# A change to a kernel

A Trainium2 kernel in raw Bass. Each change is traced through the code before it is run; then its result is given, and at the end why.

## The inputs

From the reference program:

~~~python
kernel_name = 'mk_xattn_ffn_d1_seqx_r4_ae64a7'
~~~

The reference program's inputs, by name, type and shape:

~~~text
x: float32 [4, 512, 512]
ctx_1024: float32 [4, 512, 256]
L0_xattn_in_proj_w: float32 [512, 256]
L0_xattn_conv_w: float32 [512, 1, 4]
L0_xattn_conv_b: float32 [512]
L0_xattn_x_proj_w: float32 [48, 512]
L0_xattn_dt_proj_w: float32 [512, 16]
L0_xattn_dt_proj_b: float32 [512]
L0_xattn_A_log: float32 [512, 16]
L0_xattn_D: float32 [512]
L0_ffn_factors: float32 [8, 512, 512]
L0_ffn_bias: float32 [512]
~~~

## The kernel

This version passes the check below. Parts that the changes do not touch are left out, as marked.

~~~python
from contextlib import ExitStack
import concourse.bass as bass
from concourse import mybir
ALU = mybir.AluOpType
ACT = mybir.ActivationFunctionType
F32 = mybir.dt.float32
BF16 = mybir.dt.bfloat16
P = 128
BATCH, L, DM = 4, 512, 256
DI, N, TAPS, RANK = 512, 16, 4, 16
KB = DI // P
CB = DM // P
FR = 8
PAIRS = N // 2
STEPS = BATCH * KB
EPS = 1e-5
H_RING = 8
BC_ROW = 32
BIAS_ROWS = (0, 64, 96)
WARM_UP = 32
SCALE_SLOTS = (4, 5, 6, 7)
MEAN, VAR, NORM, TURN, EVAC, LAYER, FINAL = range(7)
RAW_STATS = {8: ((12, 4), (12, 6), (12, 7)), 9: ((13, 3), (13, 4), (13, 5)),
             10: ((13, 6), (13, 7), (14, 2)), 11: ((14, 3), (14, 4), (14, 5))}
RAW_LAYER = {8: (13, 4), 9: (14, -1), 10: (14, 4), 11: (15, -1)}
RAW_FINAL = {8: (13, 7), 9: (14, 3), 10: (14, 7), 11: (15, 3)}
RAW_BIAS = {8: (13, 3), 9: (14, 1), 10: (14, 4), 11: (15, 2)}
W_ORDER = ((2, 0), (2, 1), (2, 2), (3, 3), (2, 3), (3, 0), (3, 1), (3, 2))
W_STEP = (10, 10, 11, 11, 12, 13, 14, 15)
POLY_BELOW = 2.0 ** -7
RESET = 1e28
SLOWEST = -1e-25
POOL_C = (0, 2, 4)
SUM_ORDER = (1, 0, 3, 2, 5, 4, 6, 7)
C_LAG = 3
SQ_SCALE = 3.0 ** -0.5
def build(nc, x, ctxT, w_inT, channel, x_projT, dt_wT, factors, bias, out):
    bc_dram = nc.dram_tensor("bc_scratch", (BATCH, 2 * N, L), F32, kind="Internal").ap()
    with ExitStack() as ctx:
        def sb(name, shape, dt=F32):
            return ctx.enter_context(nc.sbuf_tensor(name, shape, dt))
        def ps(name, shape):
            return ctx.enter_context(nc.psum_tensor(name, shape, F32))
        def sem(name):
            return ctx.enter_context(nc.semaphore(name))
        ident = sb("ident", [P, P])
# ... lines 47 to 49 left out
        w_in = sb("w_in", [P, CB, DI])
# ... lines 51 to 55 left out
        w_x = sb("w_x", [P, KB, 2 * N + BC_ROW])
# ... lines 57 to 59 left out
        ctx_sb = sb("ctx_sb", [P, CB, L])
        x1 = sb("x1", [P, BATCH * KB * DI])
        b_rep = sb("b_rep", [P, PAIRS, 2, L])
        c_rep = sb("c_rep", [P, PAIRS, 2, L])
        dt_low = sb("dt_low", [BC_ROW + 2 * N, L])
        bc = dt_low
# ... lines 66 to 71 left out
        l_dt = sb("l_dt", [P, L])
        q_dt = sb("q_dt", [P, L])
        dt = sb("dt", [P, 2, L])
        dtu = sb("dtu", [P, 2, L])
# ... lines 76 to 81 left out
        bias_row = xn
# ... lines 83 to 87 left out
        eps_col, sq_col, below_col, above_col = (cols[:, i:i + 1] for i in range(4))
        dA = ps("dA", [P, 2, 2, L])
        y = ps("y", [P, L])
        work0 = ps("work0", [P, L])
        work1 = ps("work1", [P, L])
        work2 = ps("work2", [P, L])
        w_x_landed, w_dt_landed, bias_landed, ch_landed = (
            sem(f"{n}_landed") for n in ("w_x", "w_dt", "bias", "ch"))
        w_in_landed = [sem(f"w_in_landed{c}") for c in range(CB)]
        first_ctx_landed = [sem(f"first_ctx_landed{c}") for c in range(CB)]
        ctx_landed = sem("ctx_landed")
        x_landed = sem("x_landed")
        ident_zero = sem("ident_zero")
        ident_ready = sem("ident_ready")
# ... lines 102 to 113 left out
        conv = sem("conv")
        u_done = sem("u_done")
        mulb_first = sem("mulb_first")
# ... lines 117 to 119 left out
        bc_evac = sem("bc_evac")
        dtl_evac = sem("dtl_evac")
        bc_stored = sem("bc_stored")
        b_landed = [sem(f"b_landed{j}") for j in range(PAIRS)]
        c_landed = [sem(f"c_landed{j}") for j in range(PAIRS)]
        d_mm, d_relu, d_abs, d_exp, d_sq, d_far, d_ln, d_poly, d_log, d_dt, d_dtu = (
            sem(f"d_{n}") for n in ("mm", "relu", "abs", "exp", "sq", "far", "ln", "poly", "log", "dt", "dtu"))
        y_init = sem("y_init")
        exp_done = sem("exp_done")
        mulb = sem("mulb")
# ... lines 130 to 152 left out
        def x1_block(b, k):
            return x1[:, bass.ds(b * (KB * DI) + k * DI, DI)]
        first_banks = [work0, work1, work2, y]
        z_bank = [work2[:], work1[:], dA[:, 0, 0, :], dA[:, 0, 1, :]]
        conv_order = [(n, i) for m in (0, 2) for i in range(1, TAPS) for n in (m, m + 1)]
        conv_order += [(n, i) for n in range(KB, STEPS) for i in range(1, TAPS)]
        def conv_count(n, i=TAPS - 1):
            return conv_order.index((n, i)) + 1
        def blocks_at(part, s, at):
            early = {t: ((t + KB, 4), (t + KB, 6), (t + KB, 7), (t + KB + 1, 0), (t + KB + 1, 4),
                         (t + KB + 2, -1), (t + KB + 2, 2)) for t in range(2 * KB)}
            if part <= NORM:
                early.update(RAW_STATS)
            return [t for t, parts in early.items() if parts[part] == (s, at)]
        def turned_by(s):
            return sum(at <= s for at in W_STEP)
        def w_at(s):
            return [w for w, at in zip(W_ORDER, W_STEP) if at == s]
        def rows_T(b, k):
            return x1_block(0, k) if b == 2 else acc[:, k, :]
        def on_pool(p):
            return p % PAIRS in POOL_C
        def pool_products(p):
            return sum(on_pool(q) for q in range(p + 1))
        def dve_products(p):
            return p + 1 - pool_products(p)
        def wait_product(eng, p):
            if on_pool(p):
                eng.wait_ge(pmulc, pool_products(p))
            else:
                eng.wait_ge(mulc, dve_products(p))
        def sums_to_free(p):
            return p // PAIRS * PAIRS + SUM_ORDER.index(p % PAIRS) + 1
        def dt_bank(n):
            return y if n == 0 else work2
        def x1_columns(b, k):
            return x1[:, bass.ds(b * (KB * DI), KB * DI)].rearrange("p (t d) -> p t d", t=KB)[:, :, k * P:(k + 1) * P]
        block = ctx.enter_context(nc.Block())
        @block.sync
        def _(sp):
            for c in range(CB):
                sp.dma_start(ctx_sb[:, c, :], ctxT[c * P:(c + 1) * P, 0, :]).then_inc(first_ctx_landed[c], 16)
                sp.dma_start(w_in[:, c, :], w_inT[c * P:(c + 1) * P, :]).then_inc(w_in_landed[c], 16)
            sp.dma_start(chan[:], channel.rearrange("(k p) t -> p k t", p=P)).then_inc(ch_landed, 16)
            sp.wait_ge(pads_ready, 1)
            for row in BIAS_ROWS:
                sp.dma_start(bias_row[row:row + 1, :], bias).then_inc(bias_landed, 16)
            sp.dma_start(w_x[:], x_projT.rearrange("(k p) e -> p k e", p=P)).then_inc(w_x_landed, 16)
            sp.dma_start(w_dt[0:RANK + 1, :], dt_wT).then_inc(w_dt_landed, 16)
            def load_x(b):
                if b > 0:
                    sp.wait_ge(x_landed, b * 16)
                sp.dma_start(x1[:, b * KB * DI:(b + 1) * KB * DI].rearrange("p (t d) -> p t d", t=KB),
                             x[b].rearrange("(t p) d -> p t d", p=P)).then_inc(x_landed, 16)
            load_x(0)
            sp.wait_ge(in_mm, KB)
            sp.dma_start(ctx_sb[:], ctxT[:, 1, :].rearrange("(c p) l -> p c l", p=P)).then_inc(ctx_landed, 16)
            load_x(1)
            def spread_bc(b):
                sp.wait_ge(bc_evac, b + 1)
                sp.dma_start(bc_dram[bass.ds(b, 1)].rearrange("b n l -> (b n) l"),
                             bc[BC_ROW:BC_ROW + 2 * N, :]).then_inc(bc_stored, 16)
                sp.wait_ge(bc_stored, (b + 1) * 16)
                rows = bc_dram[bass.ds(b, 1)].rearrange("b n l -> b (n l)")
                for j in range(PAIRS + 1):
                    if j < PAIRS:
                        if b > 0:
                            sp.wait_ge(mulb, b * (KB * PAIRS) - PAIRS + j + 1)
                        sp.dma_start(b_rep[:, j].rearrange("p i l -> p (i l)"),
                                     rows[:, 2 * j * L:(2 * j + 2) * L].to_broadcast([P, 2 * L])
                                     ).then_inc(b_landed[j], 16)
                    if j > 0:
                        if b > 0:
                            wait_product(sp, b * (KB * PAIRS) - PAIRS + j - 1)
                        sp.dma_start(c_rep[:, j - 1].rearrange("p i l -> p (i l)"),
                                     rows[:, (N + 2 * j - 2) * L:(N + 2 * j) * L].to_broadcast([P, 2 * L])
                                     ).then_inc(c_landed[j - 1], 16)
            def store(b, k):
                if b < BATCH - 2:
                    sp.wait_ge(t_final, b * KB + k + 1)
                elif b < BATCH - 1:
                    sp.wait_ge(r_final, k + 1)
                else:
                    sp.wait_ge(z_final, k + 1)
                sp.dma_start(out[bass.ds(b, 1), k * P:(k + 1) * P, :].rearrange("b p d -> (b p) d"),
                             x1_block(b, k)).then_inc(first_stored if b == 0 else out_stored, 16)
# ... lines 239 to 261 left out
            for k in range(KB):
                store(BATCH - 1, k)
            sp.wait_ge(first_stored, KB * 16)
            sp.wait_ge(out_stored, (STEPS - KB) * 16)
        @block.tensor
        def _(pe):
            def in_proj(bank, k, first=False):
                for c in range(CB):
                    if first:
                        pe.wait_ge(first_ctx_landed[c], 16)
                        pe.wait_ge(w_in_landed[c], 16)
                    mm = pe.matmul(bank[:], w_in[:, c, k * P:(k + 1) * P], ctx_sb[:, c, :],
                                   start=(c == 0), stop=(c == CB - 1))
                mm.then_inc(in_mm, 1)
            def x_proj(b):
                for k in range(KB):
                    if b == 0:
                        pe.wait_ge(u_done, k + 1)
                    mm = pe.matmul(work2[0:2 * N + BC_ROW, :], w_x[:, k, :], u[:, b % 2, k, :], start=(k == 0),
                                   stop=(k == KB - 1))
                mm.then_inc(x_mm, 1)
            def dt_proj(n):
                if n >= 2:
                    pe.wait_ge(d_dt, n)
                pe.matmul(dt_bank(n)[:], w_dt[0:BC_ROW, n % KB * P:(n % KB + 1) * P], dt_low[0:BC_ROW, :], start=True, stop=True
                          ).then_inc(d_mm, 1)
            def turn_y(s):
                pe.wait_ge(gated, s + 1)
                for t in range(KB):
                    tr = pe.transpose(work0[:, t * P:(t + 1) * P], yg[:, t * P:(t + 1) * P], ident[:])
                tr.then_inc(y_turned, 1)
            def turn_xn(t):
                pe.wait_ge(t_xn, t + 1)
                if t > 0:
                    pe.wait_ge(t_final, t)
                for k in range(KB):
                    tr = pe.transpose(work1[:, k * P:(k + 1) * P], xn[:, k * P:(k + 1) * P], ident[:])
                tr.then_inc(t_turned, 1)
# ... lines 300 to 307 left out
            def raw_layer(t):
                pe.wait_ge(w_evac, W_ORDER.index((2, KB - 1)) + 1)
                if t == 2 * KB:
                    pe.wait_ge(t_final, 2 * KB)
                else:
                    pe.wait_ge(r_final, t - 2 * KB)
                for k in range(KB):
                    mm = pe.matmul(work1[:], rows_T(2, k)[:, t % KB * P:(t % KB + 1) * P], fsum[:, k, :],
                                   start=(k == 0), stop=(k == KB - 1))
                mm.then_inc(r_mm, 1)
# ... lines 318 to 324 left out
            def factor_mean():
                pe.wait_ge(f_landed, FR * 16)
                pe.wait_ge(mean_w_ready, 1)
                for k in range(KB):
                    mm = pe.matmul(work1[:], mean_w[:], fsum[:, k, :], start=(k == 0), stop=(k == KB - 1))
                mm.then_inc(f_mean, 1)
            def last_layer(t):
                pe.wait_ge(t_xnT, t + 1)
                for k in range(KB):
                    pe.matmul(work1[:], xnT[:, k, :], fsum[:, k, :], start=(k == 0), stop=False)
                pe.matmul(work1[:], ones[:], bias_parts[:], start=False, stop=False)
                pe.matmul(work1[:], ident[:], x1_block(t // KB, t % KB), start=False, stop=True).then_inc(t_ffn, 1)
            def state_sum(s, j):
                wait_product(pe, s * PAIRS + j)
                for i in range(2):
                    mm = pe.matmul(y[:], ident[:], h[:, (s * PAIRS + j) % H_RING, i, :], start=False,
                                   stop=(j == SUM_ORDER[-1] and i == 1))
                mm.then_inc(summed, 1)
            def step(s):
                b, k = divmod(s, KB)
                nu = s + KB + 2
                new_batch = k == KB - 2 and b + 1 < BATCH
                for t in blocks_at(LAYER, s, -1):
                    last_layer(t)
                for t in [t for t in RAW_LAYER if RAW_LAYER[t] == (s, -1)]:
                    raw_layer(t)
                if s == KB:
                    factor_mean()
                if s > 0:
                    if turned_by(s - 1) > 0:
                        pe.wait_ge(w_evac, turned_by(s - 1))
                    pe.wait_ge(conv, conv_count(min(s + KB + 1, STEPS - 1)))
                    turn_y(s - 1)
                else:
                    pe.wait_ge(d_dt, 1)
                pe.matmul(y[:], diag_d[:, k, :], u[:, b % 2, k, :], start=True, stop=False).then_inc(y_init, 1)
                for i, j in enumerate(SUM_ORDER):
                    state_sum(s, j)
                    for t in blocks_at(TURN, s, i):
                        turn_xn(t)
                    if i in (1, 4):
                        for w in w_at(s)[i // 4:i // 4 + 1]:
                            turn_w(s, w)
                    if i == 1 and nu < STEPS:
                        pe.wait_ge(ctx_landed, nu // KB * 16)
                        if s > 0:
                            pe.wait_ge(x1_added, s)
                        else:
                            pe.wait_ge(conv, conv_count(KB))
                        in_proj(work0, nu % KB)
                    if i == 2 and not new_batch and s + 2 < STEPS:
                        dt_proj(s + 2)
                    if i == 2 and new_batch:
                        pe.wait_ge(d_dt, s + 2)
                        pe.wait_ge(u_done, s + KB + 2)
                        x_proj(b + 1)
                    for t in [t for t in RAW_LAYER if RAW_LAYER[t] == (s, i)]:
                        raw_layer(t)
                    if s == STEPS - 1 and i == 2:
                        pe.wait_ge(d_dt, STEPS)
                        z_layer(0, (0, 1))
                    if s == STEPS - 1 and i == 4:
                        pe.wait_ge(r_final, KB)
                        z_layer(1, (0, 1))
                    if s == STEPS - 1 and i == 6:
                        z_layer(0, (2,))
                        z_layer(1, (2,))
                    if i == 5 and new_batch:
                        pe.wait_ge(bc_evac, b + 2)
                        pe.wait_ge(dtl_evac, b + 2)
                        dt_proj(s + 2)
            pe.wait_ge(ones_ready, 1)
            for _ in range(WARM_UP):
                pe.matmul(y[:, 0:P], ones[:], ones[:], start=True, stop=True)
            for k in range(KB):
                in_proj(first_banks[k], k, first=(k == 0))
            pe.wait_ge(w_x_landed, 16)
            pe.wait_ge(pads_ready, 1)
            pe.wait_ge(conv, conv_count(2))
            x_proj(0)
            pe.wait_ge(w_dt_landed, 16)
            pe.wait_ge(conv, conv_count(KB - 1))
            pe.wait_ge(dtl_evac, 1)
            dt_proj(0)
            pe.wait_ge(ctx_landed, 16)
            in_proj(work0, 0)
            in_proj(work1, 1)
            pe.wait_ge(bc_evac, 1)
            dt_proj(1)
            pe.wait_ge(ident_ready, 1)
            pe.wait_ge(diag_ready, KB)
            for s in range(STEPS):
                if s == KB + 2:
# ... lines 418 to 420 left out
            z_layer(2, (0,))
            pe.wait_ge(w_evac, len(W_ORDER))
            turn_y(STEPS - 1)
            for t in range(KB):
# ... lines 425 to 431 left out
        def _(act):
            def conv_tap(bank, n):
                act.wait_ge(in_mm, n + 1)
                if n >= KB:
                    act.wait_ge(u_done, n - KB + 1)
                act.activation(acc[:, n % KB, :], bank[:], ACT.Identity, bias=cb[:, n % KB:n % KB + 1],
                               scale=cw[:, n % KB, TAPS - 1:TAPS]).then_inc(tap, 1)
            def first_silu(k):
                act.wait_ge(conv, conv_count(k))
                act.activation(u[:, 0, k, :], acc[:, k, :], ACT.Silu).then_inc(u_done, 1)
            def silu_batch(b):
                act.wait_ge(conv, conv_count(b * KB + KB - 1))
                if b >= 2:
                    act.wait_ge(y_init, (b - 1) * KB)
                    act.wait_ge(d_dtu, (b - 1) * KB)
                act.activation(u[:, b % 2], acc[:], ACT.Silu).then_inc(u_done, KB)
# ... lines 448 to 454 left out
            def minus_mean(mv, b, k, scratch, done):
                act.activation(scratch, x1_block(b, k), ACT.Copy, scale=-1.0 / DI, accum_out=mv[:, k, 0:1]
                               ).then_inc(done, 1)
            def var_sum(mv, b, k, scratch, after, n, done):
                act.wait_ge(after, n)
                act.activation(scratch, x1_block(b, k), ACT.Square, bias=mv[:, k, 0:1], accum_out=mv[:, k, 1:2]
                               ).then_inc(done, 1)
            def lnv(r, mv, ks, after, n, done, scale=1.0):
                act.wait_ge(after, n)
                act.activation(r[:, 0, ks], mv[:, ks, 1], ACT.Ln, bias=eps_col, scale=scale).then_inc(done, 1)
            def nb(r, mv, k, after, n, done):
                act.wait_ge(after, n)
                act.activation(r[:, 2, k:k + 1], mv[:, k, 0:1], ACT.Identity, scale=r[:, 1, k:k + 1]
                               ).then_inc(done, 1)
            def expv(r, ks, after, n, done):
                act.wait_ge(after, n)
                act.activation(r[:, 1, ks], r[:, 0, ks], ACT.Exp, scale=-0.5).then_inc(done, 1)
            def norm(dst, b, k, r, done):
                act.activation(dst, x1_block(b, k), ACT.Identity, bias=r[:, 2, k:k + 1],
                               scale=r[:, 1, k:k + 1]).then_inc(done, 1)
            def x_evac(b):
                act.wait_ge(x_mm, b + 1)
                if b > 0:
                    act.wait_ge(bc_stored, b * 16)
                    act.wait_ge(d_mm, b * KB)
                act.activation(bc[BC_ROW:BC_ROW + 2 * N, :], work2[BC_ROW:BC_ROW + 2 * N, :], ACT.Copy
                               ).then_inc(bc_evac, 1)
                if b > 0:
                    act.activation(dt_low[0:RANK, :], work2[0:RANK, :], ACT.Copy).then_inc(dtl_evac, 1)
            def softplus_signs(n):
                act.wait_ge(d_mm, n + 1)
                if n > 0:
                    act.wait_ge(d_dt, n)
                if n >= 2:
                    act.wait_ge(exp_done, (n - 1) * (2 * PAIRS))
                    act.wait_ge(dt_reset, n - 1)
                act.activation(dt[:, n % 2, :], dt_bank(n)[:], ACT.Relu).then_inc(d_relu, 1)
                act.wait_ge(d_relu, n + 1)
                act.activation(dt_bank(n)[:], dt_bank(n)[:], ACT.Abs).then_inc(d_abs, 1)
            def softplus_parts(n):
                act.wait_ge(d_abs, n + 1)
                act.activation(dt_bank(n)[:], dt_bank(n)[:], ACT.Exp, scale=-1.0).then_inc(d_exp, 1)
                act.wait_ge(d_exp, n + 1)
                act.activation(q_dt[:], dt_bank(n)[:], ACT.Square, scale=SQ_SCALE, bias=sq_col).then_inc(d_sq, 1)
                act.activation(l_dt[:], dt_bank(n)[:], ACT.Abs, bias=below_col).then_inc(d_far, 1)
                act.wait_ge(d_far, n + 1)
                act.activation(l_dt[:], l_dt[:], ACT.Ln, bias=above_col).then_inc(d_ln, 1)
            def w_copy(w):
                act.wait_ge(w_turned, W_ORDER.index(w) + 1)
                if w[0] == 2:
                    act.wait_ge(first_stored, KB * 16)
                else:
                    act.wait_ge(u_done, STEPS)
                act.activation(rows_T(*w), work0[:], ACT.Copy).then_inc(w_evac, 1)
            def t_xn_(t):
                act.wait_ge(t_nb, t + 1)
                norm(xn[:], t // KB, t % KB, t_r, t_xn)
            def t_xnT_(t):
                act.wait_ge(t_turned, t + 1)
                if t > 0:
                    act.wait_ge(t_ffn, t)
                act.activation(xnT[:].rearrange("p k l -> p (k l)"), work1[:], ACT.Copy).then_inc(t_xnT, 1)
            def t_final_(t):
                act.wait_ge(t_ffn, t + 1)
                act.activation(x1_block(t // KB, t % KB), work1[:], ACT.Copy).then_inc(t_final, 1)
            def decay(s, k, j, i):
                act.activation(dA[:, j % 2, i, :], dt[:, k % 2, :], ACT.Exp,
                               scale=a_neg[:, k, 2 * j + i:2 * j + i + 1]).then_inc(exp_done, 1)
            def decays(s, k, j):
                p = s * PAIRS + j
                if p >= 2 and on_pool(p - 2):
                    act.wait_ge(scanned, p - 1)
                elif p >= 2:
                    act.wait_ge(mulc, dve_products(p - 2))
                decay(s, k, j, 0)
                decay(s, k, j, 1)
            def step(s):
# ... lines 532 to 534 left out
                for j in range(PAIRS):
                    decays(s, k, j)
                    if s == KB + 1 and j in SCALE_SLOTS:
                        i = SCALE_SLOTS.index(j)
                        act.wait_ge(f_centred, i + 1)
                        act.activation(fsum[:, i, :], fsum[:, i, :], ACT.Copy, scale=FR ** -0.5).then_inc(f_scaled, 1)
                    if j == 0 and is_d:
                        softplus_signs(s + 1)
                    if j == 1 and is_d:
                        softplus_parts(s + 1)
                    if s == KB and j == 3:
                        act.wait_ge(f_mean, 1)
                        act.activation(row_b[:], work1[:], ACT.Copy).then_inc(f_mean_evac, 1)
                    for t in blocks_at(FINAL, s, j):
                        t_final_(t)
                    if j == 2 and is_g:
                        act.wait_ge(x_landed, (b + 2) * 16)
                        act.wait_ge(g_nb, b + 1)
                        minus_mean(g_mv, b + 1, k, g_scratch, g_mean)
# ... lines 554 to 601 left out
            for k in range(KB):
                first_silu(k)
            act.preload_act_table_set("natural_log_exp_and_others")
            act.activation(a_neg[:], a_log, ACT.Exp).then_inc(a_exp, 1)
            x_evac(0)
            softplus_signs(0)
            softplus_parts(0)
            conv_tap(work0, KB)
            conv_tap(work1, KB + 1)
            lnv(g_r, g_mv, slice(0, KB), g_aggr, KB, g_lnv)
            expv(g_r, slice(0, KB), g_lnv, 1, g_expv)
            act.wait_ge(a_ready, 1)
# ... lines 614 to 620 left out
        def _(dve):
            def conv_part(bank, n, i):
                if i == 1:
                    dve.wait_ge(tap, n + 1)
                else:
                    dve.wait_ge(conv, conv_count(n, i - 1))
                k = n % KB
                dve.scalar_tensor_tensor(out=acc[:, k, i:L], in0=bank[:, 0:L - i],
                                         scalar=cw[:, k, TAPS - 1 - i:TAPS - i], in1=acc[:, k, i:L],
                                         op0=ALU.mult, op1=ALU.add).then_inc(conv, 1)
            def split_bias(i, part):
                rows = slice(BIAS_ROWS[i], P)
                if part == 0:
                    if i == 0:
                        dve.wait_ge(bias_landed, 16 * len(BIAS_ROWS))
                    else:
                        dve.wait_ge(bias_rest, i)
                    dve.tensor_copy(bias_parts[rows, :], bias_row[rows, :]).then_inc(bias_split, 1)
                else:
                    dve.wait_ge(bias_split, i)
                    dve.tensor_tensor(bias_row[rows, :], bias_row[rows, :], bias_parts[rows, :], ALU.subtract
                                      ).then_inc(bias_rest, 1)
            def stats(stat, b, k, done):
                dve.bn_stats(stat[:, k, :], x1_block(b, k)).then_inc(done, 1)
            def aggr(mv, stat, k, after, n, done):
                dve.wait_ge(after, n)
                dve.bn_aggr(mv[:, k, :], stat[:, k, :]).then_inc(done, 1)
            def shift(r, mv, ks, after, n, done, sign=-1.0):
                dve.wait_ge(after, n)
                dve.scalar_tensor_tensor(out=r[:, 2, ks], in0=mv[:, ks, 0], scalar=sign, in1=r[:, 1, ks],
                                         op0=ALU.mult, op1=ALU.mult).then_inc(done, 1)
            def softplus_poly(n):
                dve.wait_ge(d_sq, n + 1)
                dve.wait_ge(d_far, n + 1)
                dve.scalar_tensor_tensor(out=dt_bank(n)[:], in0=q_dt[:], scalar=13.0 / 16.0, in1=dt_bank(n)[:],
                                         op0=ALU.add, op1=ALU.mult).then_inc(d_poly, 1)
            def softplus_sum(n):
                dve.wait_ge(d_ln, n + 1)
                dve.wait_ge(d_poly, n + 1)
                dve.tensor_tensor(dt_bank(n)[:], dt_bank(n)[:], l_dt[:], ALU.min).then_inc(d_log, 1)
                dve.wait_ge(d_log, n + 1)
                dve.tensor_tensor(dt[:, n % 2, :], dt_bank(n)[:], dt[:, n % 2, :], ALU.add).then_inc(d_dt, 1)
            def raw_final(t):
                dve.wait_ge(r_mm, t - 2 * KB + 1)
                dve.wait_ge(r_bias, t - 2 * KB + 1)
                dve.wait_ge(t_expv, t + 1)
                dve.scalar_tensor_tensor(out=x1_block(2, t % KB), in0=work1[:], scalar=t_r[:, 1, t % KB:t % KB + 1],
                                         in1=x1_block(2, t % KB), op0=ALU.mult, op1=ALU.add).then_inc(r_final, 1)
            def scan(s, j):
                dve.wait_ge(exp_done, (s * PAIRS + j) * 2 + 2)
                if s * PAIRS + j == 0:
                    dve.wait_ge(mulb_first, 1)
                else:
                    dve.wait_ge(mulb, s * PAIRS + j + 1)
                pair = h[:, (s * PAIRS + j) % H_RING].rearrange("p i l -> p (i l)")
                decay = dA[:, j % 2].rearrange("p i l -> p (i l)")
                dve.tensor_tensor_scan(pair if j in POOL_C else decay, decay, pair, 0.0, ALU.mult, ALU.add
                                       ).then_inc(scanned, 1)
            def times_c(b, s, j):
                dve.wait_ge(scanned, s * PAIRS + j + 1)
                dve.wait_ge(c_landed[j], (b + 1) * 16)
                dve.tensor_tensor(h[:, (s * PAIRS + j) % H_RING], dA[:, j % 2], c_rep[:, j], ALU.mult
                                  ).then_inc(mulc, 1)
            def gate_y(s):
                dve.wait_ge(summed, (s + 1) * PAIRS)
                dve.wait_ge(g_done, s + 1)
                if s > 0:
                    dve.wait_ge(y_turned, s)
                dve.tensor_tensor(yg[:], y[:], gate[:, s % KB, :], ALU.mult).then_inc(gated, 1)
            def add_x1(s):
                b, k = divmod(s, KB)
                dve.wait_ge(y_turned, s + 1)
                dve.wait_ge(g_done, (b + 1) * KB)
                dve.tensor_tensor(x1_columns(b, k), work0[:].rearrange("p (t d) -> p t d", t=KB),
                                  x1_columns(b, k), ALU.add).then_inc(x1_added, 1)
            def step(s):
                b, k = divmod(s, KB)
                nv = s + KB + 2
                is_c, is_d = nv < STEPS, s + 1 < STEPS
                for j in range(PAIRS):
                    scan(s, j)
                    if j == 0 and s > 0 and nv - 1 < STEPS:
                        conv_part(work0, nv - 1, 3)
                    if j == 1 and s > 0:
                        gate_y(s - 1)
                    if j == 3 and s > 0:
                        add_x1(s - 1)
                    if j == 2 and is_d:
                        softplus_poly(s + 1)
                        softplus_sum(s + 1)
                    if j == 5 and k == KB - 1 and b + 1 < BATCH:
                        shift(g_r, g_mv, slice(0, KB), g_expv, b + 2, g_nb, 1.0)
                    for t in [t for t in RAW_FINAL if RAW_FINAL[t] == (s, j)]:
                        raw_final(t)
                    if j == 6 and is_c:
                        conv_part(work0, nv, 1)
                    if j == 7 and is_c:
                        conv_part(work0, nv, 2)
                    if j not in POOL_C:
                        times_c(b, s, j)
            dve.memset(ones[:], 1.0).then_inc(ones_ready, 1)
            dve.memset(mean_w[:], 1.0 / DI).then_inc(mean_w_ready, 1)
            dve.memset(eps_col, EPS)
            dve.memset(sq_col, -0.75 * SQ_SCALE)
            dve.memset(below_col, -POLY_BELOW)
            dve.memset(above_col, 1.0 + POLY_BELOW)
            dve.memset(w_dt[:], 0.0)
            dve.memset(bias_row[:], 0.0)
            dve.memset(dt_low[:], 1.0).then_inc(pads_ready, 1)
            for i in range(2 * len(BIAS_ROWS) - 1):
                split_bias((i + 1) // 2, i % 2)
            for m in (0, 2):
                for i in range(1, TAPS):
                    for n in (m, m + 1):
                        conv_part(first_banks[n], n, i)
            dve.wait_ge(ident_ready, 1)
            dve.wait_ge(ch_landed, 16)
            for k in range(KB):
                dve.tensor_scalar(diag_d[:, k, :], ident[:], dsk[:, k:k + 1], None, ALU.mult).then_inc(diag_ready, 1)
            dve.wait_ge(x_mm, 1)
            dve.tensor_copy(dt_low[0:RANK, :], work2[0:RANK, :]).then_inc(dtl_evac, 1)
            dve.wait_ge(a_exp, 1)
            dve.tensor_scalar(a_neg[:], a_neg[:], -1.0, SLOWEST, ALU.mult, ALU.min).then_inc(a_ready, 1)
            dve.wait_ge(x_landed, 16)
            for k in range(KB):
                stats(g_stat, 0, k, g_bn)
            for k in range(KB):
                aggr(g_mv, g_stat, k, g_bn, k + 1, g_aggr)
            softplus_poly(0)
            softplus_sum(0)
            for i in range(1, TAPS):
                conv_part(work0, KB, i)
            dve.wait_ge(d_dt, 1)
            dve.wait_ge(u_done, 1)
            dve.tensor_tensor(dtu[:, 0, :], dt[:, 0, :], u[:, 0, 0, :], ALU.mult).then_inc(d_dtu, 1)
            dve.wait_ge(d_dtu, 1)
            dve.memset(dt[:, 0, 0:1], RESET).then_inc(dt_reset, 1)
            for i in range(1, TAPS):
                conv_part(work1, KB + 1, i)
            shift(g_r, g_mv, slice(0, KB), g_expv, 1, g_nb)
            dve.wait_ge(b_landed[0], 16)
            dve.tensor_tensor(h[:, 0], b_rep[:, 0], dtu[:, 0, :].unsqueeze(1).to_broadcast([P, 2, L]), ALU.mult
                              ).then_inc(mulb_first, 1)
            for s in range(STEPS):
                step(s)
            gate_y(STEPS - 1)
# ... lines 767 to 779 left out
        def _(pool):
            def dt_times_u(n, k):
                pool.wait_ge(d_dt, n + 1)
                pool.wait_ge(u_done, n + 1)
                pool.tensor_tensor(dtu[:, k % 2, :], dt[:, k % 2, :], u[:, n // KB % 2, k, :], ALU.mult).then_inc(d_dtu, 1)
                pool.wait_ge(d_dtu, n + 1)
                pool.memset(dt[:, k % 2, 0:1], RESET).then_inc(dt_reset, 1)
            def times_c(p):
                pool.wait_ge(scanned, p + 1)
                pool.wait_ge(c_landed[p % PAIRS], (p // (KB * PAIRS) + 1) * 16)
                pool.tensor_tensor(h[:, p % H_RING], h[:, p % H_RING], c_rep[:, p % PAIRS], ALU.mult
                                   ).then_inc(pmulc, 1)
# ... lines 792 to 798 left out
            def load_factor(r):
                src = factors[r].rearrange("(k p) e -> p k e", p=P)
                if r == 0:
                    pool.dma_start(fsum[:], src).then_inc(f_landed, 16)
                else:
                    pool.wait_ge(f_landed, r * 16)
                    pool.dma_start(fsum[:], src, accum_op=ALU.add).then_inc(f_landed, 16)
            def centre(k):
                pool.wait_ge(f_mean_evac, 1)
                pool.tensor_tensor(fsum[:, k, :], fsum[:, k, :], row_b[:], ALU.subtract).then_inc(f_centred, 1)
            def late_column(half):
                cols = slice(half * (L // 2), (half + 1) * (L // 2))
                pool.wait_ge(gated, STEPS)
                pool.wait_ge(w_evac, W_ORDER.index((3, KB - 1)) + 1)
                pool.tensor_tensor(acc[:, KB - 1, cols], acc[:, KB - 1, cols], yg[:, cols], ALU.add
                                   ).then_inc(z_late, 1)
            def raw_bias(t):
                pool.wait_ge(t_var, t + 1)
                pool.wait_ge(w_turned, W_ORDER.index((2, KB - 1)) + 1)
                pool.wait_ge(row_landed, 16)
                pool.tensor_tensor(x1_block(2, t % KB), x1_block(2, t % KB), row_b[:], ALU.add).then_inc(r_bias, 1)
            def with_bias(t):
                pool.wait_ge(x1_added, STEPS)
                pool.wait_ge(row_landed, 16)
                pool.tensor_tensor(h[:, t, 0, :], x1_block(BATCH - 1, t), row_b[:], ALU.add).then_inc(z_bias, 1)
            def step(s):
                b, k = divmod(s, KB)
                for j in range(PAIRS):
                    p = s * PAIRS + j
                    if j % 4 == 1 and s > 0 and 3 + 2 * (s - 1) + j // 4 < FR:
                        load_factor(3 + 2 * (s - 1) + j // 4)
                    if s == KB + 1 and j % 2 == 1:
                        centre(j // 2)
                    for t in [t for t in RAW_BIAS if RAW_BIAS[t] == (s, j)]:
                        raw_bias(t)
                    if p > 0:
                        times_b(b, s, k, j)
                    if p >= C_LAG and on_pool(p - C_LAG):
                        times_c(p - C_LAG)
                if s + 1 < STEPS:
                    dt_times_u(s + 1, (k + 1) % KB)
            pool.memset(ident[:], 0.0).then_inc(ident_zero, 1)
            pool.wait_ge(ident_zero, 1)
            pool.affine_select(out=ident[:], in_=ident[:], compare_op=ALU.not_equal, fill=1.0, base=0,
                               pattern=[[-1, P]], channel_multiplier=1).then_inc(ident_ready, 1)
            pool.wait_ge(x_landed, 16)
            for r in range(3):
                load_factor(r)
            for s in range(STEPS):
                pool.wait_ge(d_dtu, s + 1)
                step(s)
# ... lines 850 to 857 left out
def kernel(**inputs):
# ... lines 859 to 879 left out
    args = [nc.dram_tensor(n, v.shape, mybir.dt.from_np(v.dtype), kind="ExternalInput").ap()
            for n, v in arrays.items()]
    out = nc.dram_tensor("out", (BATCH, L, DI), F32, kind="ExternalOutput").ap()
# ... lines 883 to 886 left out
~~~

## The check

Each version is built for the chip and then run in the instruction-level simulator with its race detector on. The run must end, and the outputs must be finite and agree with the reference within bounds. A version can fail by a data race, a semaphore race, a deadlock, NaN or inf, wrong values, a read of memory that it has not written, or a refusal by the build. The simulator fills memory that was never written with NaN and refuses most reads of bytes that still belong to an earlier tile.

## Change 1, to the kernel above

~~~diff
--- before.py
+++ after.py
@@ -93,7 +93,9 @@
         work2 = ps("work2", [P, L])
         w_x_landed, w_dt_landed, bias_landed, ch_landed = (
             sem(f"{n}_landed") for n in ("w_x", "w_dt", "bias", "ch"))
-        w_in_landed = [sem(f"w_in_landed{c}") for c in range(CB)]
+        w_in_first = sem("w_in_first")
+        w_in_rest = sem("w_in_rest")
+        b_first = sem("b_first")
         first_ctx_landed = [sem(f"first_ctx_landed{c}") for c in range(CB)]
         ctx_landed = sem("ctx_landed")
         x_landed = sem("x_landed")
@@ -156,6 +158,9 @@
         z_bank = [work2[:], work1[:], dA[:, 0, 0, :], dA[:, 0, 1, :]]
         conv_order = [(n, i) for m in (0, 2) for i in range(1, TAPS) for n in (m, m + 1)]
         conv_order += [(n, i) for n in range(KB, STEPS) for i in range(1, TAPS)]
+        first_bc = dA[0:BC_ROW + 2 * N, 0, 0, :]
+        first_spread = [("b", 1), ("c", 1), ("b", 2), ("c", 0), ("b", 3), ("c", 3), ("b", 4), ("c", 2), ("b", 5),
+                        ("c", 5), ("b", 6), ("c", 4), ("b", 7), ("c", 6), ("c", 7), ("b", 0)]
         def conv_count(n, i=TAPS - 1):
             return conv_order.index((n, i)) + 1
         def blocks_at(part, s, at):
@@ -190,13 +195,13 @@
         block = ctx.enter_context(nc.Block())
         @block.sync
         def _(sp):
-            for c in range(CB):
-                sp.dma_start(ctx_sb[:, c, :], ctxT[c * P:(c + 1) * P, 0, :]).then_inc(first_ctx_landed[c], 16)
-                sp.dma_start(w_in[:, c, :], w_inT[c * P:(c + 1) * P, :]).then_inc(w_in_landed[c], 16)
+            w_columns = w_inT.rearrange("(c p) e -> p c e", p=P)
+            sp.dma_start(ctx_sb[:, 0, :], ctxT[0:P, 0, :]).then_inc(first_ctx_landed[0], 16)
+            sp.dma_start(w_in[:, :, 0:P], w_columns[:, :, 0:P]).then_inc(w_in_first, 16)
+            sp.dma_start(ctx_sb[:, 1, :], ctxT[P:2 * P, 0, :]).then_inc(first_ctx_landed[1], 16)
             sp.dma_start(chan[:], channel.rearrange("(k p) t -> p k t", p=P)).then_inc(ch_landed, 16)
+            sp.dma_start(w_in[:, :, P:DI], w_columns[:, :, P:DI]).then_inc(w_in_rest, 16)
             sp.wait_ge(pads_ready, 1)
-            for row in BIAS_ROWS:
-                sp.dma_start(bias_row[row:row + 1, :], bias).then_inc(bias_landed, 16)
             sp.dma_start(w_x[:], x_projT.rearrange("(k p) e -> p k e", p=P)).then_inc(w_x_landed, 16)
             sp.dma_start(w_dt[0:RANK + 1, :], dt_wT).then_inc(w_dt_landed, 16)
             def load_x(b):
@@ -205,6 +210,8 @@
                 sp.dma_start(x1[:, b * KB * DI:(b + 1) * KB * DI].rearrange("p (t d) -> p t d", t=KB),
                              x[b].rearrange("(t p) d -> p t d", p=P)).then_inc(x_landed, 16)
             load_x(0)
+            for row in BIAS_ROWS:
+                sp.dma_start(bias_row[row:row + 1, :], bias).then_inc(bias_landed, 16)
             sp.wait_ge(in_mm, KB)
             sp.dma_start(ctx_sb[:], ctxT[:, 1, :].rearrange("(c p) l -> p c l", p=P)).then_inc(ctx_landed, 16)
             load_x(1)
@@ -214,19 +221,28 @@
                              bc[BC_ROW:BC_ROW + 2 * N, :]).then_inc(bc_stored, 16)
                 sp.wait_ge(bc_stored, (b + 1) * 16)
                 rows = bc_dram[bass.ds(b, 1)].rearrange("b n l -> b (n l)")
+                def spread_b(j):
+                    sp.dma_start(b_rep[:, j].rearrange("p i l -> p (i l)"),
+                                 rows[:, 2 * j * L:(2 * j + 2) * L].to_broadcast([P, 2 * L])
+                                 ).then_inc(b_landed[j], 16)
+                def spread_c(j):
+                    sp.dma_start(c_rep[:, j].rearrange("p i l -> p (i l)"),
+                                 rows[:, (N + 2 * j) * L:(N + 2 * j + 2) * L].to_broadcast([P, 2 * L])
+                                 ).then_inc(c_landed[j], 16)
+                if b == 0:
+                    for kind, j in first_spread:
+                        if kind == "b":
+                            spread_b(j)
+                        else:
+                            spread_c(j)
+                    return
                 for j in range(PAIRS + 1):
                     if j < PAIRS:
-                        if b > 0:
-                            sp.wait_ge(mulb, b * (KB * PAIRS) - PAIRS + j + 1)
-                        sp.dma_start(b_rep[:, j].rearrange("p i l -> p (i l)"),
-                                     rows[:, 2 * j * L:(2 * j + 2) * L].to_broadcast([P, 2 * L])
-                                     ).then_inc(b_landed[j], 16)
+                        sp.wait_ge(mulb, b * (KB * PAIRS) - PAIRS + j + 1)
+                        spread_b(j)
                     if j > 0:
-                        if b > 0:
-                            wait_product(sp, b * (KB * PAIRS) - PAIRS + j - 1)
-                        sp.dma_start(c_rep[:, j - 1].rearrange("p i l -> p (i l)"),
-                                     rows[:, (N + 2 * j - 2) * L:(N + 2 * j) * L].to_broadcast([P, 2 * L])
-                                     ).then_inc(c_landed[j - 1], 16)
+                        wait_product(sp, b * (KB * PAIRS) - PAIRS + j - 1)
+                        spread_c(j - 1)
             def store(b, k):
                 if b < BATCH - 2:
                     sp.wait_ge(t_final, b * KB + k + 1)
@@ -269,7 +285,7 @@
                 for c in range(CB):
                     if first:
                         pe.wait_ge(first_ctx_landed[c], 16)
-                        pe.wait_ge(w_in_landed[c], 16)
+                        pe.wait_ge(w_in_first, 16)
                     mm = pe.matmul(bank[:], w_in[:, c, k * P:(k + 1) * P], ctx_sb[:, c, :],
                                    start=(c == 0), stop=(c == CB - 1))
                 mm.then_inc(in_mm, 1)
@@ -277,7 +293,7 @@
                 for k in range(KB):
                     if b == 0:
                         pe.wait_ge(u_done, k + 1)
-                    mm = pe.matmul(work2[0:2 * N + BC_ROW, :], w_x[:, k, :], u[:, b % 2, k, :], start=(k == 0),
+                    mm = pe.matmul(first_bc if b == 0 else work2[0:2 * N + BC_ROW, :], w_x[:, k, :], u[:, b % 2, k, :], start=(k == 0),
                                    stop=(k == KB - 1))
                 mm.then_inc(x_mm, 1)
             def dt_proj(n):
@@ -348,8 +364,6 @@
                     last_layer(t)
                 for t in [t for t in RAW_LAYER if RAW_LAYER[t] == (s, -1)]:
                     raw_layer(t)
-                if s == KB:
-                    factor_mean()
                 if s > 0:
                     if turned_by(s - 1) > 0:
                         pe.wait_ge(w_evac, turned_by(s - 1))
@@ -372,6 +386,8 @@
                         else:
                             pe.wait_ge(conv, conv_count(KB))
                         in_proj(work0, nu % KB)
+                    if s == KB and i == 2:
+                        factor_mean()
                     if i == 2 and not new_batch and s + 2 < STEPS:
                         dt_proj(s + 2)
                     if i == 2 and new_batch:
@@ -397,10 +413,11 @@
             for _ in range(WARM_UP):
                 pe.matmul(y[:, 0:P], ones[:], ones[:], start=True, stop=True)
             for k in range(KB):
+                if k == 1:
+                    pe.wait_ge(w_in_rest, 16)
                 in_proj(first_banks[k], k, first=(k == 0))
             pe.wait_ge(w_x_landed, 16)
             pe.wait_ge(pads_ready, 1)
-            pe.wait_ge(conv, conv_count(2))
             x_proj(0)
             pe.wait_ge(w_dt_landed, 16)
             pe.wait_ge(conv, conv_count(KB - 1))
@@ -408,10 +425,15 @@
             dt_proj(0)
             pe.wait_ge(ctx_landed, 16)
             in_proj(work0, 0)
+            pe.wait_ge(ident_ready, 1)
+            pe.wait_ge(bc_evac, 1)
+            for i in range(2):
+                row = BC_ROW + i
+                mm = pe.matmul(dA[:, 1, i, :], ident[0:BC_ROW + 2 * N, row:row + 1].to_broadcast([BC_ROW + 2 * N, P]),
+                               bc[:], start=True, stop=True)
+            mm.then_inc(b_first, 1)
             in_proj(work1, 1)
-            pe.wait_ge(bc_evac, 1)
             dt_proj(1)
-            pe.wait_ge(ident_ready, 1)
             pe.wait_ge(diag_ready, KB)
             for s in range(STEPS):
                 if s == KB + 2:
@@ -477,7 +499,8 @@
                 if b > 0:
                     act.wait_ge(bc_stored, b * 16)
                     act.wait_ge(d_mm, b * KB)
-                act.activation(bc[BC_ROW:BC_ROW + 2 * N, :], work2[BC_ROW:BC_ROW + 2 * N, :], ACT.Copy
+                source = first_bc if b == 0 else work2
+                act.activation(bc[BC_ROW:BC_ROW + 2 * N, :], source[BC_ROW:BC_ROW + 2 * N, :], ACT.Copy
                                ).then_inc(bc_evac, 1)
                 if b > 0:
                     act.activation(dt_low[0:RANK, :], work2[0:RANK, :], ACT.Copy).then_inc(dtl_evac, 1)
@@ -491,9 +514,14 @@
                 act.activation(dt[:, n % 2, :], dt_bank(n)[:], ACT.Relu).then_inc(d_relu, 1)
                 act.wait_ge(d_relu, n + 1)
                 act.activation(dt_bank(n)[:], dt_bank(n)[:], ACT.Abs).then_inc(d_abs, 1)
+            def first_abs():
+                act.wait_ge(d_mm, 1)
+                act.activation(q_dt[:], dt_bank(0)[:], ACT.Abs).then_inc(d_abs, 1)
+                act.wait_ge(d_relu, 1)
             def softplus_parts(n):
                 act.wait_ge(d_abs, n + 1)
-                act.activation(dt_bank(n)[:], dt_bank(n)[:], ACT.Exp, scale=-1.0).then_inc(d_exp, 1)
+                act.activation(dt_bank(n)[:], q_dt[:] if n == 0 else dt_bank(n)[:], ACT.Exp, scale=-1.0
+                               ).then_inc(d_exp, 1)
                 act.wait_ge(d_exp, n + 1)
                 act.activation(q_dt[:], dt_bank(n)[:], ACT.Square, scale=SQ_SCALE, bias=sq_col).then_inc(d_sq, 1)
                 act.activation(l_dt[:], dt_bank(n)[:], ACT.Abs, bias=below_col).then_inc(d_far, 1)
@@ -522,6 +550,11 @@
                                scale=a_neg[:, k, 2 * j + i:2 * j + i + 1]).then_inc(exp_done, 1)
             def decays(s, k, j):
                 p = s * PAIRS + j
+                if p == 0:
+                    act.wait_ge(bc_evac, 1)
+                    act.wait_ge(dtl_evac, 1)
+                if p == 1:
+                    act.wait_ge(mulb_first, 1)
                 if p >= 2 and on_pool(p - 2):
                     act.wait_ge(scanned, p - 1)
                 elif p >= 2:
@@ -542,7 +575,9 @@
                         softplus_signs(s + 1)
                     if j == 1 and is_d:
                         softplus_parts(s + 1)
-                    if s == KB and j == 3:
+                    if s == 0 and j == 1:
+                        conv_tap(work1, KB + 1)
+                    if s == KB and j == 5:
                         act.wait_ge(f_mean, 1)
                         act.activation(row_b[:], work1[:], ACT.Copy).then_inc(f_mean_evac, 1)
                     for t in blocks_at(FINAL, s, j):
@@ -602,12 +637,11 @@
             for k in range(KB):
                 first_silu(k)
             act.preload_act_table_set("natural_log_exp_and_others")
+            x_evac(0)
             act.activation(a_neg[:], a_log, ACT.Exp).then_inc(a_exp, 1)
-            x_evac(0)
-            softplus_signs(0)
+            first_abs()
             softplus_parts(0)
             conv_tap(work0, KB)
-            conv_tap(work1, KB + 1)
             lnv(g_r, g_mv, slice(0, KB), g_aggr, KB, g_lnv)
             expv(g_r, slice(0, KB), g_lnv, 1, g_expv)
             act.wait_ge(a_ready, 1)
@@ -699,6 +733,12 @@
                 is_c, is_d = nv < STEPS, s + 1 < STEPS
                 for j in range(PAIRS):
                     scan(s, j)
+                    if s == 0 and j in (0, 1):
+                        conv_part(work0, KB, j + 1)
+                    if s == 0 and j == 1:
+                        conv_part(work0, KB, 3)
+                    if s == 0 and j in (3, 4, 5):
+                        conv_part(work1, KB + 1, j - 2)
                     if j == 0 and s > 0 and nv - 1 < STEPS:
                         conv_part(work0, nv - 1, 3)
                     if j == 1 and s > 0:
@@ -727,8 +767,6 @@
             dve.memset(w_dt[:], 0.0)
             dve.memset(bias_row[:], 0.0)
             dve.memset(dt_low[:], 1.0).then_inc(pads_ready, 1)
-            for i in range(2 * len(BIAS_ROWS) - 1):
-                split_bias((i + 1) // 2, i % 2)
             for m in (0, 2):
                 for i in range(1, TAPS):
                     for n in (m, m + 1):
@@ -738,7 +776,9 @@
             for k in range(KB):
                 dve.tensor_scalar(diag_d[:, k, :], ident[:], dsk[:, k:k + 1], None, ALU.mult).then_inc(diag_ready, 1)
             dve.wait_ge(x_mm, 1)
-            dve.tensor_copy(dt_low[0:RANK, :], work2[0:RANK, :]).then_inc(dtl_evac, 1)
+            dve.tensor_copy(dt_low[0:RANK, :], first_bc[0:RANK, :]).then_inc(dtl_evac, 1)
+            dve.wait_ge(d_mm, 1)
+            dve.tensor_scalar(dt[:, 0, :], dt_bank(0)[:], 0.0, None, ALU.max).then_inc(d_relu, 1)
             dve.wait_ge(a_exp, 1)
             dve.tensor_scalar(a_neg[:], a_neg[:], -1.0, SLOWEST, ALU.mult, ALU.min).then_inc(a_ready, 1)
             dve.wait_ge(x_landed, 16)
@@ -748,19 +788,17 @@
                 aggr(g_mv, g_stat, k, g_bn, k + 1, g_aggr)
             softplus_poly(0)
             softplus_sum(0)
-            for i in range(1, TAPS):
-                conv_part(work0, KB, i)
             dve.wait_ge(d_dt, 1)
             dve.wait_ge(u_done, 1)
             dve.tensor_tensor(dtu[:, 0, :], dt[:, 0, :], u[:, 0, 0, :], ALU.mult).then_inc(d_dtu, 1)
             dve.wait_ge(d_dtu, 1)
             dve.memset(dt[:, 0, 0:1], RESET).then_inc(dt_reset, 1)
-            for i in range(1, TAPS):
-                conv_part(work1, KB + 1, i)
+            dve.wait_ge(b_first, 1)
+            dve.tensor_tensor(h[:, 0], dA[:, 1], dtu[:, 0, :].unsqueeze(1).to_broadcast([P, 2, L]), ALU.mult
+                              ).then_inc(mulb_first, 1)
             shift(g_r, g_mv, slice(0, KB), g_expv, 1, g_nb)
-            dve.wait_ge(b_landed[0], 16)
-            dve.tensor_tensor(h[:, 0], b_rep[:, 0], dtu[:, 0, :].unsqueeze(1).to_broadcast([P, 2, L]), ALU.mult
-                              ).then_inc(mulb_first, 1)
+            for i in range(2 * len(BIAS_ROWS) - 1):
+                split_bias((i + 1) // 2, i % 2)
             for s in range(STEPS):
                 step(s)
             gate_y(STEPS - 1)
@@ -825,8 +863,8 @@
                 b, k = divmod(s, KB)
                 for j in range(PAIRS):
                     p = s * PAIRS + j
-                    if j % 4 == 1 and s > 0 and 3 + 2 * (s - 1) + j // 4 < FR:
-                        load_factor(3 + 2 * (s - 1) + j // 4)
+                    if j % 4 == 1 and s + j // 4 > 0 and 2 * s + j // 4 < FR:
+                        load_factor(2 * s + j // 4)
                     if s == KB + 1 and j % 2 == 1:
                         centre(j // 2)
                     for t in [t for t in RAW_BIAS if RAW_BIAS[t] == (s, j)]:
@@ -841,9 +879,8 @@
             pool.wait_ge(ident_zero, 1)
             pool.affine_select(out=ident[:], in_=ident[:], compare_op=ALU.not_equal, fill=1.0, base=0,
                                pattern=[[-1, P]], channel_multiplier=1).then_inc(ident_ready, 1)
-            pool.wait_ge(x_landed, 16)
-            for r in range(3):
-                load_factor(r)
+            pool.wait_ge(x_landed, 2 * 16)
+            load_factor(0)
             for s in range(STEPS):
                 pool.wait_ge(d_dtu, s + 1)
                 step(s)
~~~

### Trace

1. The hunks in order:
   - Semaphores `w_in_landed[c]` become `w_in_first`, `w_in_rest`, and `b_first` is new.
   - `first_bc` names `dA[0:64, 0, 0, :]`, the first dA bank; `first_spread` lists 16 DMAs.
   - SP loads `w_in` by columns and `bias_row` after `load_x(0)`. Batch 0 spreads in a new order.
   - PE: `x_proj(0)` writes `first_bc` and loses its `conv` wait. `factor_mean` moves to s=4, i=2. Two broadcast matmuls fill `dA[:, 1, i, :]`.
   - ACT: `x_evac(0)` reads `first_bc`. `first_abs` puts |y| in `q_dt`. Waits appear at p=0 and p=1. `conv_tap(work1, 5)` moves into step 0, and the mean evacuation to j=5.
   - DVE: taps of n=4, 5 move into step 0, relu(0) comes from DVE, `h[:, 0]` comes from `dA[:, 1]`, and `split_bias` is later.
   - Pool: factor loads are rescheduled.

2. `w_in`: does any matmul read columns not yet landed? k=0 reads columns 0:128 for c=0,1 after `pe.wait_ge(w_in_first, 16)`, each c also after its own context wait. k=1..3 read columns 128:512 after `pe.wait_ge(w_in_rest, 16)`. Each semaphore has one DMA, so 16 is its full count.

3. `first_bc`: `x_proj(0)` is the first writer of that bank. Its removed wait `conv_count(2)` protected work2, which conv read for n=2. The next work2 writer is `dt_proj(1)`, behind `pe.wait_ge(conv, conv_count(KB - 1))`, which is 12, all first taps. `dt_proj(0)` writes y, bank of n=3, behind the same wait. ACT reads partitions 32:64 and DVE 0:16, different quadrants of the bank. The Trainium skill's PSUM page lets different quadrants of one bank be accessed together.

4. First overwrite of dA: decay p=0 writes `dA[:, 0]` behind `bc_evac` 1 and `dtl_evac` 1, so both readers have ended. Decay p=1 writes `dA[:, 1]` behind `mulb_first` 1, whose instruction is the DVE read of `dA[:, 1]`. Both slots are closed.

5. Broadcast matmul: lhsT is column 32+i of `ident` over 64 partitions, repeated to 128 columns. The output at every m is bc row 32+i, B rows 0 and 1, which were `b_rep[:, 0]`. Contraction is 64 on both operands, and each output is 512 fp32, one bank. It reads all 64 rows of `bc`: rows 0:16 after `dtl_evac`, rows 16:32 from the memset behind `pads_ready`, rows 32:64 after `bc_evac`. Every row is finite, so zero times a pad adds no NaN. `ident_ready` is waited. The DVE product has one PSUM input and one SBUF input, which is legal. `x_evac(1)` rewrites bc after `d_mm` 4, later than these matmuls on PE.

6. Softplus of n=0: ACT writes |y| to `q_dt`, DVE writes max(y,0) to `dt[:, 0]`. May Exp overwrite y while DVE still reads it? `act.wait_ge(d_relu, 1)` is after the Abs and before `softplus_parts(0)`, so no. Exp reads `q_dt` behind `d_abs` 1, and Square rewrites `q_dt` behind `d_exp` 1. `softplus_sum(0)` reads `dt[:, 0]` behind `d_ln`, which follows `d_relu`. At n=1 ACT supplies `d_relu` 2 after having observed 1; no wait is met by a different increment.

7. Can those two reads of y overlap? Both wait only for `d_mm` 1: `act.activation(q_dt[:], dt_bank(0)[:], ACT.Abs)` and `dve.tensor_scalar(dt[:, 0, :], dt_bank(0)[:], ...)`. Nothing orders them. The skill's PSUM page says that ScalarE and VectorE reads of one bank and quadrant collide on silicon, reads included. This is a real hardware hazard. For memory ordering there is no write between them, so their order cannot change a value in the simulator. Whether its detector reports a read against a read is not settled by the printed lines. This stays open as the main risk.

8. Taps of n=4, 5: the order on `conv` must match `conv_order`. DVE issues (4,1) at j=0, (4,2) and (4,3) at j=1, (5,1..3) at j=3,4,5, then (6,1),(6,2) at j=6,7, and (6,3) at s=1, j=0. Counts run 13..15, 16..18, 19..21, in order. PE's `in_proj(work0, 2)` waits for `conv_count(4)` = 15, so work0 is free. work1 is next written at s=4, far after count 18.

9. Does step 0 stall? ACT j=1 needs `mulb_first`, given before `step(0)`, and `d_mm` 2 from `dt_proj(1)`, issued before the PE loop. It then emits tap 6, which DVE wants at j=3. ACT p=2 needs `scanned` 1. ACT p=3 needs `mulc` 1, which DVE gives at j=1 once c1 lands, the second DMA of `first_spread`. PE's sum of j=0 needs Pool's product at p=3, which needs scan 0 and c0. No cycle appears.

10. `first_spread` holds b and c for 0..7, once each. The new `spread_c(j)` offset `(N + 2 * j) * L` equals the old one with j-1 replaced. b0 is last, and DVE no longer waits for `b_landed[0]`. Its next reader is `times_b` at p=8; that body is left out, so its wait cannot be traced.

11. Factor loads: r=0 before the loop, r=1 at s=0 j=5, then 2,3 / 4,5 / 6,7 at s=1,2,3: eight, each waiting `r * 16`. The condition ends at 2s+j//4 = 8. `x_landed` 32 needs `load_x(1)`, behind `in_mm` 4, which is early. `factor_mean` at s=4, i=2 needs `f_landed` 128, issued by Pool in step 3. ACT evacuates at j=5, PE's sums 1, 0, 3 need no decay beyond j=3, and add_x1(3), needed by i=1, is at DVE j=3. `turn_xn(0)` at (5,0) waits for `t_xn`, issued by ACT at j=7, after the evacuation on its strict FIFO. `centre` waits for `f_mean_evac`.

12. Bias: the memset of `bias_row` precedes `pads_ready`, which SP waits for before the DMAs. `split_bias` waits for 48 and runs before scan 0. ACT writes `xn` at s=4, long after. `bias_parts` is first read by PE at s=6.

13. ACT and DVE prologues: `a_exp` comes after `x_evac(0)` and before `first_abs`. DVE waits `x_mm`, `d_mm`, then `a_exp`. `g_aggr` 4 is issued before `softplus_poly(0)`, and `lnv` comes after `softplus_parts(0)`. Neither waits on something behind itself.

14. Weighing: values, counts and buffer reuse close on the printed lines. The riskiest new access is dA used as scratch, closed by the `bc_evac`, `dtl_evac` and `mulb_first` waits in `decays`. The unordered pair of reads of y could be reported as a bank conflict, and `times_b` is unseen. A pass is the likelier forecast, with B as the alternative.

Verdict before the run: it passes the check (chance of passing: 62 in 100).

### Result

The version failed with a data race.

~~~text
PsumBankConflict: PSUM bank conflict (core 0): Activation READ(y) and the earlier DVE READ(y) both use PSUM bank 4, partitions 0-31, and nothing orders them: the earlier instruction is DVE instruction #27 and engine Activation is only synchronized with DVE instructions through #26.
Prior Instruction I-2224 : DVE TensorScalarPtr wait:S[d_mm]>=1 out=[dt.float32@dt_set:[[1024, 128], [1, 512]]] in=[dt.float32@y_set:[[512, 128], [1, 512]], 0] op0=AluOpType.max reverse0=False op1=AluOpType.bypass reverse1=False apply_transpose=False is_tensor_scalar_addr=False is_scalar_tensor_tensor=False is_tensor_tensor_scan=False negate_second_output=False  update:S[d_relu]++1
Current Instruction I-1151 : ACT Activation wait:S[d_mm]>=1 out=[dt.float32@q_dt_set:[[512, 128], [1, 512]]] in=[dt.float32@y_set:[[512, 128], [1, 512]], 0, 1, 0] func=ActivationFunctionType.Abs  update:S[d_abs]++1
~~~

## Trying a fix

Step 7 found this pair. The message names `y`, bank 4: DVE's max (#27, `d_relu`) and ACT's Abs (`d_abs`) wait only for `d_mm`, while Activation knows DVE through #26. `first_abs` must wait for `d_relu` before reading, instead of after it.

~~~diff
--- before.py
+++ after.py
@@ -517,6 +517,6 @@
             def first_abs():
                 act.wait_ge(d_mm, 1)
+                act.wait_ge(d_relu, 1)
                 act.activation(q_dt[:], dt_bank(0)[:], ACT.Abs).then_inc(d_abs, 1)
-                act.wait_ge(d_relu, 1)
             def softplus_parts(n):
                 act.wait_ge(d_abs, n + 1)
~~~

The moved wait places the Abs read after DVE's completed read of `y`, and still keeps Exp behind both. DVE reaches its max after `x_mm` and `d_mm` 1, neither of which needs `first_abs`, so no cycle forms. Counts stay the same. The remaining risk is a second fault hidden behind this one, in the broadcast matmuls, the moved conv taps or the unseen `times_b`; the printed waits make that the less likely outcome. Chance of passing: 82 in 100.

The patched version passed the check.

The pass confirms that the moved wait closes the pair without a deadlock and that no second fault stood behind it in the simulator; the patched version was not run on a chip. It cures the fault and gives up only the overlap of Abs and max. The cause's "must wait for `d_relu` before reading" is too strong: DVE waiting for `d_abs` 1 before its max would order them too. `act.wait_ge(d_mm, 1)` is now redundant.

## Why change 1 failed

The rule that decides the case is in the Trainium skill's PSUM page: two engines on one bank and quadrant must be ordered, reads included. It measured ScalarE-read with VectorE-read raising `PSUM_COLLISION` on 20/20 executes, and found that colliding readers mostly get wrong data, so on a chip overlapping reads can raise the error and return wrong values. In the passing kernel `softplus_signs(0)` issued Relu and Abs both on ACT, so no second engine read y then.

The trace in hindsight. Step 7 found the exact pair, wrote "Nothing orders them", and cited the page's rule. It called the pair a real hardware hazard and the main risk, but left open "Whether its detector reports a read against a read". Its argument that "there is no write between them" concerns values and does not answer a bank conflict. The check's text does not mention bank conflicts, but the page that step 7 cited counts reads against reads.

Placing `act.wait_ge(d_relu, 1)` against the Abs showed the gap before any run, and moving that one line up is all that the patched version needed. Step 14 ranked an unordered pair, one that no wait closed, below a pass at 62.

Step 14 also named dA as scratch the riskiest access, a place that steps 3 to 5 had already closed, when y was the open one. Step 6 is right about the Exp overwrite, but does not order the two reads of y. The counts in steps 8, 9 and 11 hold on recount: `conv` 13 to 21, `mulc` 1 for p=3, and eight factor loads.

To carry over. When two of TensorE, ScalarE and VectorE access the same PSUM bank and quadrant, check that a wait, or a chain of waits, orders the two accesses, even when both only read. A wait placed after an engine's access does not order that access behind the other engine's.
